# Hand-synchronised DLRM tower in raw Bass: pipelined three-layer CIN with table gathers, bf16 three-way splits, block-diagonal Gram stage and MLP head

A Trainium2 kernel in raw Bass, reviewed for correctness before it was run.

## The reference

~~~python
import numpy as np
import jax
import jax.numpy as jnp
def _softmax(x, axis=-1):
    return jax.nn.softmax(x, axis=axis)
def _gelu(x):
    return jax.nn.gelu(x, approximate=True)
def _silu(x):
    return jax.nn.silu(x)
def _sigmoid(x):
    return jax.nn.sigmoid(x)
def _layernorm(x, axis=-1, eps=1e-05):
    m = jnp.mean(x, axis=axis, keepdims=True)
    v = jnp.var(x, axis=axis, keepdims=True)
    return (x - m) / jnp.sqrt(v + eps)
def _scatter_add(tgt, idx, src, axis=0):
    return tgt.at[idx].add(src)
def _segment_sum(src, seg, n):
    return jax.ops.segment_sum(src, seg, n)
kernel_name = 'mk_dlrm_tower_d1_rec_r8_dc53af'
def setup_inputs(seed: int=0):
    np.random.seed(seed)
    _w = jnp.asarray
    def _rec_inputs():
        import jax
        import jax.numpy as jnp
        _tk = jax.random.key(seed)
        dense_ctx = jax.random.normal(jax.random.fold_in(_tk, 190), (2048, 16), jnp.float32)
        ids = jnp.stack([jax.random.randint(jax.random.fold_in(_tk, 200 + f), (2048,), 0, v, jnp.int32) for f, v in enumerate([125000, 125000, 125000, 1250, 12500, 1250, 12500, 125000, 125000, 1000, 125000, 1250, 12500, 125000, 125000, 125000, 125000, 12500, 12500, 1000, 125000, 12500, 125000, 1000])], axis=1)
        tbl_0 = 0.05 * jax.random.normal(jax.random.fold_in(_tk, 500 + 0), (125000, 16), jnp.float32)
        tbl_1 = 0.05 * jax.random.normal(jax.random.fold_in(_tk, 500 + 1), (125000, 16), jnp.float32)
        tbl_2 = 0.05 * jax.random.normal(jax.random.fold_in(_tk, 500 + 2), (125000, 16), jnp.float32)
        tbl_3 = 0.05 * jax.random.normal(jax.random.fold_in(_tk, 500 + 3), (1250, 16), jnp.float32)
        tbl_4 = 0.05 * jax.random.normal(jax.random.fold_in(_tk, 500 + 4), (12500, 16), jnp.float32)
        tbl_5 = 0.05 * jax.random.normal(jax.random.fold_in(_tk, 500 + 5), (1250, 16), jnp.float32)
        tbl_6 = 0.05 * jax.random.normal(jax.random.fold_in(_tk, 500 + 6), (12500, 16), jnp.float32)
        tbl_7 = 0.05 * jax.random.normal(jax.random.fold_in(_tk, 500 + 7), (125000, 16), jnp.float32)
        tbl_8 = 0.05 * jax.random.normal(jax.random.fold_in(_tk, 500 + 8), (125000, 16), jnp.float32)
        tbl_9 = 0.05 * jax.random.normal(jax.random.fold_in(_tk, 500 + 9), (1000, 16), jnp.float32)
        tbl_10 = 0.05 * jax.random.normal(jax.random.fold_in(_tk, 500 + 10), (125000, 16), jnp.float32)
        tbl_11 = 0.05 * jax.random.normal(jax.random.fold_in(_tk, 500 + 11), (1250, 16), jnp.float32)
        tbl_12 = 0.05 * jax.random.normal(jax.random.fold_in(_tk, 500 + 12), (12500, 16), jnp.float32)
        tbl_13 = 0.05 * jax.random.normal(jax.random.fold_in(_tk, 500 + 13), (125000, 16), jnp.float32)
        tbl_14 = 0.05 * jax.random.normal(jax.random.fold_in(_tk, 500 + 14), (125000, 16), jnp.float32)
        tbl_15 = 0.05 * jax.random.normal(jax.random.fold_in(_tk, 500 + 15), (125000, 16), jnp.float32)
        tbl_16 = 0.05 * jax.random.normal(jax.random.fold_in(_tk, 500 + 16), (125000, 16), jnp.float32)
        tbl_17 = 0.05 * jax.random.normal(jax.random.fold_in(_tk, 500 + 17), (12500, 16), jnp.float32)
        tbl_18 = 0.05 * jax.random.normal(jax.random.fold_in(_tk, 500 + 18), (12500, 16), jnp.float32)
        tbl_19 = 0.05 * jax.random.normal(jax.random.fold_in(_tk, 500 + 19), (1000, 16), jnp.float32)
        tbl_20 = 0.05 * jax.random.normal(jax.random.fold_in(_tk, 500 + 20), (125000, 16), jnp.float32)
        tbl_21 = 0.05 * jax.random.normal(jax.random.fold_in(_tk, 500 + 21), (12500, 16), jnp.float32)
        tbl_22 = 0.05 * jax.random.normal(jax.random.fold_in(_tk, 500 + 22), (125000, 16), jnp.float32)
        tbl_23 = 0.05 * jax.random.normal(jax.random.fold_in(_tk, 500 + 23), (1000, 16), jnp.float32)
        _rk = jax.random.fold_in(_tk, 7)
        W_top1 = 0.0693375 * jax.random.normal(jax.random.fold_in(_tk, 801), (208, 512), jnp.float32)
        W_top2 = 0.0441942 * jax.random.normal(jax.random.fold_in(_tk, 802), (512, 256), jnp.float32)
        W_top3 = 0.0625 * jax.random.normal(jax.random.fold_in(_tk, 803), (256, 1), jnp.float32)
        b_top1 = jnp.zeros((512,), jnp.float32)
        b_top2 = jnp.zeros((256,), jnp.float32)
        return (dense_ctx, ids, tbl_0, tbl_1, tbl_2, tbl_3, tbl_4, tbl_5, tbl_6, tbl_7, tbl_8, tbl_9, tbl_10, tbl_11, tbl_12, tbl_13, tbl_14, tbl_15, tbl_16, tbl_17, tbl_18, tbl_19, tbl_20, tbl_21, tbl_22, tbl_23, W_top1, b_top1, W_top2, b_top2, W_top3)
    dense_ctx, ids, tbl_0, tbl_1, tbl_2, tbl_3, tbl_4, tbl_5, tbl_6, tbl_7, tbl_8, tbl_9, tbl_10, tbl_11, tbl_12, tbl_13, tbl_14, tbl_15, tbl_16, tbl_17, tbl_18, tbl_19, tbl_20, tbl_21, tbl_22, tbl_23, W_top1, b_top1, W_top2, b_top2, W_top3 = _rec_inputs()
    def _L0_rec_setup():
        import jax, jax.numpy as jnp
        import numpy as np
        B, F, D = (512, 24, 16)
        LAYER_SIZES = [64, 64, 64]
        def _cin_forward(X0, Ws):
            F_ = X0.shape[1]
            Xk = X0
            outs = []
            for W in Ws:
                H_prev = Xk.shape[1]
                Wr = W.reshape(F_, H_prev, W.shape[1])
                Xk = jnp.einsum('bfd,bhd,fho->bod', X0, Xk, Wr)
                outs.append(Xk.sum(axis=2))
            return jnp.concatenate(outs, axis=1)
        key = jax.random.key(seed)
        k0, k1, k2, k3 = jax.random.split(key, 4)
        X0 = jax.random.normal(k0, (B, F, D), dtype=jnp.float32)
        prev = F
        Ws = []
        for k, h in zip((k1, k2, k3), LAYER_SIZES):
            Ws.append(jax.random.normal(k, (prev * F, h), dtype=jnp.float32) * 0.01)
            prev = h
        return {'X0': X0, 'W0': Ws[0], 'W1': Ws[1], 'W2': Ws[2]}
    _L0_rec_all = _L0_rec_setup()
    _L0_rec_in = {k: v for k, v in _L0_rec_all.items() if k in ('W0', 'W1', 'W2')}
    del _L0_rec_all
    return {'dense_ctx': dense_ctx, 'ids': ids, 'tbl_0': tbl_0, 'tbl_1': tbl_1, 'tbl_2': tbl_2, 'tbl_3': tbl_3, 'tbl_4': tbl_4, 'tbl_5': tbl_5, 'tbl_6': tbl_6, 'tbl_7': tbl_7, 'tbl_8': tbl_8, 'tbl_9': tbl_9, 'tbl_10': tbl_10, 'tbl_11': tbl_11, 'tbl_12': tbl_12, 'tbl_13': tbl_13, 'tbl_14': tbl_14, 'tbl_15': tbl_15, 'tbl_16': tbl_16, 'tbl_17': tbl_17, 'tbl_18': tbl_18, 'tbl_19': tbl_19, 'tbl_20': tbl_20, 'tbl_21': tbl_21, 'tbl_22': tbl_22, 'tbl_23': tbl_23, 'W_top1': W_top1, 'b_top1': b_top1, 'W_top2': W_top2, 'b_top2': b_top2, 'W_top3': W_top3, 'L0_rec_W0': _L0_rec_in['W0'], 'L0_rec_W1': _L0_rec_in['W1'], 'L0_rec_W2': _L0_rec_in['W2']}
def reference(dense_ctx, ids, tbl_0, tbl_1, tbl_2, tbl_3, tbl_4, tbl_5, tbl_6, tbl_7, tbl_8, tbl_9, tbl_10, tbl_11, tbl_12, tbl_13, tbl_14, tbl_15, tbl_16, tbl_17, tbl_18, tbl_19, tbl_20, tbl_21, tbl_22, tbl_23, W_top1, b_top1, W_top2, b_top2, W_top3, L0_rec_W0, L0_rec_W1, L0_rec_W2):
    import jax
    import jax.numpy as jnp
    def _L0_rec_ref(X0, W0, W1, W2):
        import jax, jax.numpy as jnp
        import numpy as np
        B, F, D = (512, 24, 16)
        LAYER_SIZES = [64, 64, 64]
        def _cin_forward(X0, Ws):
            F_ = X0.shape[1]
            Xk = X0
            outs = []
            for W in Ws:
                H_prev = Xk.shape[1]
                Wr = W.reshape(F_, H_prev, W.shape[1])
                Xk = jnp.einsum('bfd,bhd,fho->bod', X0, Xk, Wr)
                outs.append(Xk.sum(axis=2))
            return jnp.concatenate(outs, axis=1)
        return _cin_forward(X0, (W0, W1, W2))
    e = jnp.stack([tbl_0[ids[:, 0]], tbl_1[ids[:, 1]], tbl_2[ids[:, 2]], tbl_3[ids[:, 3]], tbl_4[ids[:, 4]], tbl_5[ids[:, 5]], tbl_6[ids[:, 6]], tbl_7[ids[:, 7]], tbl_8[ids[:, 8]], tbl_9[ids[:, 9]], tbl_10[ids[:, 10]], tbl_11[ids[:, 11]], tbl_12[ids[:, 12]], tbl_13[ids[:, 13]], tbl_14[ids[:, 14]], tbl_15[ids[:, 15]], tbl_16[ids[:, 16]], tbl_17[ids[:, 17]], tbl_18[ids[:, 18]], tbl_19[ids[:, 19]], tbl_20[ids[:, 20]], tbl_21[ids[:, 21]], tbl_22[ids[:, 22]], tbl_23[ids[:, 23]]], axis=1)
    z = _L0_rec_ref(e, L0_rec_W0, L0_rec_W1, L0_rec_W2)
    z = z.reshape(z.shape[0], -1)
    h = jnp.concatenate([z, dense_ctx], axis=1)
    h = jnp.maximum(h @ W_top1 + b_top1, 0.0)
    h = jnp.maximum(h @ W_top2 + b_top2, 0.0)
    y = h @ W_top3
    return y
_drawn_inputs = setup_inputs
def setup_inputs(seed=0):
    import zlib
    import numpy as np
    out = dict(_drawn_inputs(seed))
    spreads = {'b_top1': (0.0, 0.1), 'b_top2': (0.0, 0.1)}
    factors = {'tbl_0': 8.0,
     'tbl_1': 8.0,
     'tbl_2': 8.0,
     'tbl_3': 8.0,
     'tbl_4': 8.0,
     'tbl_5': 8.0,
     'tbl_6': 8.0,
     'tbl_7': 8.0,
     'tbl_8': 8.0,
     'tbl_9': 8.0,
     'tbl_10': 8.0,
     'tbl_11': 8.0,
     'tbl_12': 8.0,
     'tbl_13': 8.0,
     'tbl_14': 8.0,
     'tbl_15': 8.0,
     'tbl_16': 8.0,
     'tbl_17': 8.0,
     'tbl_18': 8.0,
     'tbl_19': 8.0,
     'tbl_20': 8.0,
     'tbl_21': 8.0,
     'tbl_22': 8.0,
     'tbl_23': 8.0,
     'L0_rec_W0': 8.0,
     'L0_rec_W1': 8.0,
     'L0_rec_W2': 8.0}
    for name, (base, spread) in spreads.items():
        noise = np.random.default_rng([zlib.crc32(name.encode()), seed]).standard_normal(out[name].shape)
        drawn = base * np.exp(spread * noise) if base else spread * noise
        out[name] = jnp.asarray(drawn.astype(out[name].dtype))
    for name, factor in factors.items():
        out[name] = (out[name] * factor).astype(out[name].dtype)
    return out
~~~

## The kernel

A first version; none has passed the check yet.

The kernel gathers 24 embedding rows per sample, splits them into three bf16 parts and transposes them, so that 0/1 selection matmuls can spread fields across partitions at nearly fp32 precision. The batch runs as 32 pairs of 64 samples through a three-deep software pipeline: CIN layer 0 over unordered field pairs, layer 1 over 12 chunks, and layer 2 folded into a per-sample Gram matrix against a block-diagonal copy of x0. All five engines run their own loops and are ordered only by counting semaphores. The tail applies W2 to the stored Gram matrices and runs the MLP, reusing `prod`, `x1`, `diag` and `x2` as scratch.

~~~python
from contextlib import ExitStack
import concourse.bass as bass
from concourse import mybir
F32 = mybir.dt.float32
BF16 = mybir.dt.bfloat16
I32 = mybir.dt.int32
U32 = mybir.dt.uint32
ALU = mybir.AluOpType
ACT = mybir.ActivationFunctionType
AX = mybir.AxisListType
B, F, D, H, DENSE = 2048, 24, 16, 64, 16
T1, T2 = 512, 256
TB = 128
TILES = B // TB
PAIRS = 2 * TILES
PB = TB // 2
COLS = PB * D
BLK = COLS // 2
BB = BLK // D
CH = COLS // 128
CB = 128 // D
PARTS = 3
KX = PARTS * F
SH = F // 2 + 1
SHC = 5
L0_ROWS = [SHC * F, SHC * F, 2 * F + F // 2]
FC = F // 2
GF = F + 1
HALFB = B // 2
FC_STEPS = FC // 2
def spread_schedule():
    a = [("two", 0, i) for i in range(FC_STEPS)]
    b = [("two", 1, i) for i in range(FC_STEPS)]
    s = [("one", i) for i in range(3)]
    full = [("rep",), a[0], a[1], s[0], a[2], a[3], s[1], a[4], a[5], s[2]] + b
    return full, [("rep",)] + s, a + b
FULL, FIRST, LAST = spread_schedule()
PER_SLOT = len(FULL) - 1
NZ = 4
class Slot:
    def __init__(self, q, r, number=None):
        self.q, self.r = q, r
        n = number
        self.one = n is None or n < PAIRS
        self.two = n is None or 1 <= n <= PAIRS
        self.gram = n is None or 2 <= n
        self.steps = FULL if self.one and self.two else FIRST if self.one else LAST if self.two else []
        self.split = n != 0 and (r % 2 == 0 or n == 1) and (n is None or n <= PAIRS - 4)
        self.turn = r % 2 == 1 and (n is None or n <= PAIRS - 3)
        self.number = n
        self.done = 0 if n == 0 else q * PER_SLOT - (PER_SLOT - 3)
    def nth(self, pos):
        return self.done + (pos + 1 if self.steps is LAST else pos)
    def nth_of(self, *step):
        return self.nth(self.steps.index(step))
def slots(engine):
    yield Slot(0, 0, 0)
    yield Slot(1, 1, 1)
    with engine.Fori(0, (PAIRS - 4) // 4) as i:
        for j in range(4):
            yield Slot(i * 4 + (2 + j), (2 + j) % 4)
    for n in range(PAIRS - 2, PAIRS + 2):
        yield Slot(n, n % 4, n)
def tower(nc, x):
    with ExitStack() as ctx:
        def sb(name, shape, dt=F32):
            return ctx.enter_context(nc.sbuf_tensor(name, shape, dt))
        def sem(name):
            return ctx.enter_context(nc.semaphore(name))
        w0a = sb("w0a", [SHC * F, 3, H])
        w0b = sb("w0b", [SHC * F, 3, H])
        w1 = sb("w1", [128, FC, H])
        w2 = sb("w2", [128, F, H])
        wt1a = sb("wt1a", [2 * H, T1])
        wt1b = sb("wt1b", [H + DENSE, T1])
        wt2 = sb("wt2", [128, T1 // 128, T2])
        wt3 = sb("wt3", [128, T2 // 128])
        bt1 = sb("bt1", [128, T1 // 128])
        bt2 = sb("bt2", [128, T2 // 128])
        spread_two = sb("spread_two", [KX, FC, 128], BF16)
        spread_one = sb("spread_one", [KX, 4, SHC * F], BF16)
        collect = sb("collect", [KX, F], BF16)
        ident = sb("ident", [128, 128], BF16)
        fold = sb("fold", [128, H])
        own_row = sb("own_row", [128, CB])
        idx = sb("idx", [128, 2, F], I32)
        emb = sb("emb", [TB, 2, F, D])
        rest = sb("rest", [TB, F, D])
        parts = sb("parts", [TB, D, PARTS, F], BF16)
        x0s = sb("x0s", [KX, 2, TB * D], BF16)
        rep = sb("rep", [SHC * F, COLS])
        prod = sb("prod", [128, NZ, 2, BLK])
        x1 = sb("x1", [128, 2, COLS])
        x2 = sb("x2", [128, COLS])
        x2t = sb("x2t", [128, CH, H])
        x0t = sb("x0t", [128, 2, CH, F])
        diag = sb("diag", [128, 2, CH, CB, GF])
        sum1 = sb("sum1", [128, PAIRS * BB])
        gram = sb("gram", [128, GF, HALFB])
        z12 = prod[:, 0:2].rearrange("p a b c -> p (a b c)")
        z0d = prod[:, 2:4].rearrange("p a b c -> p (a b c)")[0:H + DENSE]
        h1 = [x1[:].rearrange("p a c -> p (a c)"),
              diag[:].rearrange("p a c b f -> p (a c b f)")[:, 0:4 * 512]]
        h2 = [rep_tail[:, 0:1024] for rep_tail in (x2, sb("h2b", [128, 1024]))]
        y = sb("y", [1, B])
        ps = [ctx.enter_context(nc.psum_tensor(f"spread{i}", [128, 2, BLK], F32)) for i in range(2)]
        acc1 = ctx.enter_context(nc.psum_tensor("acc1", [128, BLK], F32))
        acc2 = ctx.enter_context(nc.psum_tensor("acc2", [128, BLK], F32))
        misc = [ctx.enter_context(nc.psum_tensor(f"misc{i}", [128, BLK], F32)) for i in range(2)]
        weights_in = sem("weights_in")
        ids_in = [sem(f"ids_in{i}") for i in range(2)]
        gathered = [sem(f"gathered{i}") for i in range(2)]
        dense_in = sem("dense_in")
        stored = sem("stored")
        w0_zeroed, w0_summed = sem("w0_zeroed"), sem("w0_summed")
        diag_ones = sem("diag_ones")
        hi_done, rest_done, mid_done, lo_done = sem("hi_done"), sem("rest_done"), sem("mid_done"), sem("lo_done")
        turned, turn_copied = sem("turned"), sem("turn_copied")
        rep_spread, rep_copied = sem("rep_spread"), sem("rep_copied")
        spread = sem("spread")
        multiplied = sem("multiplied")
        contracted = sem("contracted")
        acc1_summed, x1_copied, x2_copied = sem("acc1_summed"), sem("x1_copied"), sem("x2_copied")
        x0t_ready, x0t_copied = sem("x0t_ready"), sem("x0t_copied")
        diag_done = sem("diag_done")
        x2t_ready, x2t_copied = sem("x2t_ready"), sem("x2t_copied")
        gram_ready, gram_copied = sem("gram_ready"), sem("gram_copied")
        out2_ready, z_copied = sem("out2_ready"), sem("z_copied")
        mm1_ready, h1_done = sem("mm1_ready"), sem("h1_done")
        mm2_ready, h2_done = sem("mm2_ready"), sem("h2_done")
        mm3_ready, y_done = sem("mm3_ready"), sem("y_done")
        loads = [
            (ident[:, :], x["ident"]), (spread_one[:, :, :], x["spread_one"]), (spread_two[:, :, :], x["spread_two"]),
            (collect[:, :], x["collect"]), (fold[:, :], x["fold"]), (own_row[:, :], x["own_row"]),
        ]
        w0s = x["w0_lower"].shape[0]
        loads += [(w0a[0:SHC * F, c, :], x["w0_upper"][c * SHC * F:(c + 1) * SHC * F, :]) for c in range(2)]
        loads += [(w0a[0:L0_ROWS[2], 2, :], x["w0_upper"][2 * SHC * F:w0s + F, :])]
        loads += [(w0b[F:SHC * F, 0, :], x["w0_lower"][0:(SHC - 1) * F, :]),
                  (w0b[0:SHC * F, 1, :], x["w0_lower"][(SHC - 1) * F:(2 * SHC - 1) * F, :]),
                  (w0b[0:L0_ROWS[2], 2, :], x["w0_lower"][(2 * SHC - 1) * F:w0s, :])]
        loads += [(w1[:, :, :], x["w1"].rearrange("(c p) o -> p c o", p=128))]
        loads += [(w2[H * s:H * s + H, :, :], x["w2"].rearrange("(f h) o -> h f o", h=H)) for s in range(2)]
        loads += [(wt1a[:, :], x["wt1"][H:3 * H, :]), (wt1b[0:H, :], x["wt1"][0:H, :]),
                  (wt1b[H:H + DENSE, :], x["wt1"][3 * H:3 * H + DENSE, :]),
                  (wt2[:, :, :], x["wt2"].rearrange("(c p) n -> p c n", p=128)),
                  (wt3[:, :], x["wt3"]), (bt1[:, :], x["bt1"]), (bt2[:, :], x["bt2"])]
        ALL_LOADED = 16 * len(loads)
        def gathers_of(tile):
            return 16 * F * (tile // 2 + 1)
        block = ctx.enter_context(nc.Block())
        @block.sync
        def _(sp):
            for t in range(2):
                sp.dma_start(idx[:, t, :], x["ids"][t * TB:(t + 1) * TB, :]).then_inc(ids_in[t], 16)
            for dst, src in loads:
                sp.dma_start(dst, src).then_inc(weights_in, 16)
            with sp.Fori(0, TILES // 2 - 1) as i:
                for s in range(2):
                    sp.wait_ge(gathered[s], i * (16 * F) + 16 * F)
                    sp.dma_start(idx[:, s, :], x["ids"][bass.ds(i * (2 * TB) + (2 + s) * TB, TB), :])\
                      .then_inc(ids_in[s], 16)
            sp.wait_ge(contracted, PER_SLOT * (PAIRS - 1) + 3 + len(LAST))
            sp.dma_start(z0d[H:H + DENSE, :], x["dense_t"]).then_inc(dense_in, 16)
            sp.wait_ge(y_done, 4)
            sp.dma_start(x["out"].rearrange("b a -> a b"), y[:, :]).then_inc(stored, 16)
            sp.wait_ge(stored, 16)
        @block.gpsimd
        def _(pool):
            def gather(s, first, last):
                for f in range(first, last):
                    nc.gpsimd.indirect_dma_start(
                        out=emb[:, s, f, :], out_offset=None, in_=x["tables"][f],
                        in_offset=bass.IndirectOffsetOnAxis(ap=idx[:, s, f:f + 1].bitcast(U32), axis=0),
                    ).then_inc(gathered[s], 16)
            def diagonals(slot):
                q, s = slot.q, (slot.r - 1) % 2
                pool.wait_ge(x0t_copied, q)
                if slot.gram and slot.number != 2:
                    pool.wait_ge(gram_ready, q * 2 - 4)
                nc.gpsimd.tensor_tensor(
                    diag[:, s, :, :, 0:F], x0t[:, s, :, :].unsqueeze(2).broadcast_to([128, CH, CB, F]),
                    own_row[:, :].unsqueeze(1).unsqueeze(3).broadcast_to([128, CH, CB, F]), ALU.mult,
                ).then_inc(diag_done, 1)
            for s in range(2):
                pool.wait_ge(ids_in[s], 16)
                gather(s, 0, F)
            pool.wait_ge(weights_in, ALL_LOADED)
            for s in range(2):
                nc.gpsimd.tensor_copy(diag[:, s, :, :, F],
                                      own_row[:, :].unsqueeze(1).broadcast_to([128, CH, CB])).then_inc(diag_ones, 1)
            def slot_work(slot, fetch):
                s, half = slot.r // 2, slot.r % 2
                if fetch and half == 0:
                    if slot.number is None:
                        ids_value, rest_value = fetch
                    else:
                        t = slot.q // 2
                        ids_value, rest_value = 16 * ((t + 2) // 2 + 1), t + 1
                    pool.wait_ge(ids_in[s], ids_value)
                    pool.wait_ge(rest_done, rest_value)
                if slot.two:
                    diagonals(slot)
                if fetch:
                    gather(s, half * F // 2, (half + 1) * F // 2)
            slot_work(Slot(0, 0, 0), True)
            slot_work(Slot(1, 1, 1), True)
            with pool.Fori(0, (PAIRS - 8) // 4) as i:
                for j in range(4):
                    t0 = 1 + j // 2
                    slot_work(Slot(i * 4 + (2 + j), (2 + j) % 4),
                              (i * 16 + 16 * ((t0 + 2) // 2 + 1), i * 2 + (t0 + 1)))
            for n in range(PAIRS - 6, PAIRS + 1):
                slot_work(Slot(n, n % 4, n), n < PAIRS - 4)
        @block.scalar
        def _(act):
            copy = ACT.Copy
            def split_hi(s, gathered_value, turned_value):
                act.wait_ge(gathered[s], gathered_value)
                if turned_value is not None:
                    act.wait_ge(turned, turned_value)
                nc.scalar.activation(parts[:, :, 0, :].rearrange("p d f -> p f d"), emb[:, s, :, :], copy)\
                    .then_inc(hi_done, 1)
            def split_mid(rest_value):
                act.wait_ge(rest_done, rest_value)
                nc.scalar.activation(parts[:, :, 1, :].rearrange("p d f -> p f d"), rest[:, :, :], copy)\
                    .then_inc(mid_done, 1)
            def copy_turned(s, g, value):
                act.wait_ge(turned, value)
                nc.scalar.activation(
                    x0s[:, s, :].rearrange("k (b d) -> k d b", d=D)[:, g * 8:g * 8 + 8, :],
                    misc[g][0:KX, :].bitcast(BF16).rearrange("k (d b) -> k d b", b=TB), copy,
                ).then_inc(turn_copied, 1)
            def copy_rep(q):
                act.wait_ge(rep_spread, q + 1)
                nc.scalar.activation(rep[:, :], ps[0][0:SHC * F].rearrange("p a c -> p (a c)"), copy)\
                    .then_inc(rep_copied, 1)
            def copy_x1(slot):
                act.wait_ge(acc1_summed, slot.q + 1)
                for blk in range(2):
                    for half in range(2):
                        c = nc.scalar.activation(x1[H * half:H * half + H, slot.r % 2, blk * BLK:(blk + 1) * BLK],
                                                 acc1[H * blk:H * blk + H, :], copy)
                c.then_inc(x1_copied, 1)
            def copy_x2(slot, blk):
                act.wait_ge(contracted, slot.nth_of("two", blk, FC_STEPS - 1))
                nc.scalar.activation(x2[:, blk * BLK:(blk + 1) * BLK], acc2[:, :], copy).then_inc(x2_copied, 1)
            def copy_gram(slot, part):
                q = slot.q
                act.wait_ge(gram_ready, q * 2 + (part - 3))
                cols = 2 * CB
                first = (q - 2) * (HALFB // PAIRS) + part * cols
                nc.scalar.activation(
                    gram[:, :, bass.ds(first, cols)].rearrange("p f (c b) -> p c b f", c=2),
                    misc[part][:, 0:2 * CB * GF].rearrange("p (c b f) -> p c b f", c=2, f=GF), copy,
                ).then_inc(gram_copied, 1)
            def slot_work(slot, gathered_value):
                q, r = slot.q, slot.r
                if slot.one:
                    copy_rep(q)
                tile_s = (1 if slot.number == 1 else r // 2 + 1) % 2
                if slot.split:
                    T = 1 if slot.number == 1 else None
                    split_hi(tile_s, gathered_value, 2 if T else q + 2)
                if slot.two:
                    act.wait_ge(x0t_ready, q)
                    if slot.number is None or slot.number > 2:
                        act.wait_ge(diag_done, q - 2)
                    nc.scalar.activation(x0t[:, (r - 1) % 2, :, :], misc[0][:, 0:CH * F].rearrange("p (c f) -> p c f", f=F),
                                         copy).then_inc(x0t_copied, 1)
                if slot.gram:
                    act.wait_ge(x2t_ready, q - 1)
                    nc.scalar.activation(x2t[:, :, :], misc[1][:, :].rearrange("p (c o) -> p c o", o=H), copy)\
                        .then_inc(x2t_copied, 1)
                    copy_gram(slot, 0)
                if slot.split:
                    split_mid(2 if slot.number == 1 else T_of(slot))
                if slot.gram:
                    copy_gram(slot, 1)
                if slot.two:
                    copy_x2(slot, 0)
                if slot.turn:
                    copy_turned(((r + 1) // 2) % 2, 0, q + 2)
                    copy_turned(((r + 1) // 2) % 2, 1, q + 3)
                if slot.one:
                    copy_x1(slot)
                if slot.two:
                    copy_x2(slot, 1)
            def T_of(slot):
                return slot.half + 2 if slot.half is not None else slot.q // 2 + 2
            split_hi(0, gathers_of(0), None)
            split_mid(1)
            copy_turned(0, 0, 1)
            copy_turned(0, 1, 2)
            for n in (0, 1):
                slot = Slot(n, n, n)
                slot.half = None
                slot_work(slot, gathers_of(1))
            with act.Fori(0, (PAIRS - 4) // 4) as i:
                for j in range(4):
                    slot = Slot(i * 4 + (2 + j), (2 + j) % 4)
                    slot.half = i * 2 + (1 + j // 2)
                    slot_work(slot, i * (16 * F) + 16 * F * ((2 + j // 2) // 2 + 1))
            for n in range(PAIRS - 2, PAIRS + 2):
                slot = Slot(n, n % 4, n)
                slot.half = None
                slot_work(slot, None)
            act.wait_ge(contracted, PER_SLOT * (PAIRS - 1) + 3 + len(LAST))
            z0v = z0d[0:H, :].rearrange("p (q k b) -> p k q b", k=2, b=BB)
            for k in range(2):
                nc.scalar.activation(z0v[:, k], sum1[H * k:H * k + H, :].rearrange("p (q b) -> p q b", b=BB), copy)
            act.wait_ge(gram_copied, 2 * PAIRS)
            zv = z12.rearrange("p (c k b) -> p k c b", k=2, b=CB)
            for k in range(2):
                last = nc.scalar.activation(zv[0:H, k], gram[H * k:H * k + H, F, :].rearrange("p (c b) -> p c b", b=CB), copy)
            last.then_inc(z_copied, 1)
            for n in range(2):
                act.wait_ge(out2_ready, n + 1)
                for k in range(2):
                    last = nc.scalar.activation(
                        zv[H:2 * H, k, n * 64:(n + 1) * 64],
                        misc[n][H * k:H * k + H, :].rearrange("p (c b) -> p c b", b=CB), copy)
                last.then_inc(z_copied, 1)
            act.wait_ge(weights_in, ALL_LOADED)
            for nb in range(4):
                for m in range(T1 // 128):
                    n = nb * (T1 // 128) + m
                    act.wait_ge(mm1_ready, n + 1)
                    if m == 0 and nb >= 2:
                        act.wait_ge(mm2_ready, 2 * (nb - 1))
                    nc.scalar.activation(h1[nb % 2][:, m * 512:(m + 1) * 512], ps[n % 2][:, 0, :], ACT.Relu,
                                         bias=bt1[:, m:m + 1]).then_inc(h1_done, 1)
        @block.vector
        def _(dve):
            def split_rest(s, hi_value):
                dve.wait_ge(hi_done, hi_value)
                nc.vector.tensor_tensor(rest[:, :, :], emb[:, s, :, :], parts[:, :, 0, :].rearrange("p d f -> p f d"),
                                        ALU.subtract).then_inc(rest_done, 1)
            def split_lo(mid_value):
                dve.wait_ge(mid_done, mid_value)
                nc.vector.tensor_tensor(parts[:, :, 2, :].rearrange("p d f -> p f d"), rest[:, :, :],
                                        parts[:, :, 1, :].rearrange("p d f -> p f d"), ALU.subtract)\
                    .then_inc(lo_done, 1)
            def product(slot, pos, step):
                nth = slot.nth(pos)
                dve.wait_ge(spread, nth)
                back = 3 if pos <= 3 and slot.steps is FULL else NZ
                if slot.number is None or nth - back > 0:
                    dve.wait_ge(contracted, nth - back)
                src, dst = ps[pos % 2], prod[:, pos % NZ]
                if step[0] == "one":
                    if step[1] == 0:
                        dve.wait_ge(rep_copied, slot.q + 1)
                    rows = L0_ROWS[step[1]]
                    nc.vector.tensor_tensor(dst[0:rows].rearrange("p a c -> p (a c)"), src[0:rows].rearrange("p a c -> p (a c)"),
                                            rep[0:rows, :], ALU.mult).then_inc(multiplied, 1)
                else:
                    _, blk, i = step
                    if i == 0 and blk == 0:
                        dve.wait_ge(x1_copied, slot.q)
                    xx = x1[:, (slot.r - 1) % 2, blk * BLK:(blk + 1) * BLK].unsqueeze(1).broadcast_to([128, 2, BLK])
                    nc.vector.tensor_tensor(dst, src[:, :, :], xx, ALU.mult).then_inc(multiplied, 1)
            def sum_x1(slot):
                dve.wait_ge(contracted, slot.nth_of("one", 2))
                nc.vector.tensor_reduce(sum1[:, bass.ds(slot.q * BB, BB)], acc1[:, :].rearrange("p (b d) -> p b d", d=D),
                                        AX.X, ALU.add).then_inc(acc1_summed, 1)
            def slot_work(slot):
                T = None
                for pos, step in enumerate(slot.steps):
                    product(slot, pos, step) if step[0] != "rep" else None
                    if slot.split and pos == 3:
                        split_rest(slot.split_s, slot.split_value)
                    if slot.split and pos == 7:
                        split_lo(slot.split_value)
                    if slot.one and pos == (10 if slot.steps is FULL else 3):
                        sum_x1(slot)
            nc.vector.memset(w0b[0:F, 0, :], 0.0).then_inc(w0_zeroed, 1)
            dve.wait_ge(weights_in, ALL_LOADED)
            dve.wait_ge(w0_zeroed, 1)
            nc.vector.tensor_tensor(w0a[:, 0:2, :], w0a[:, 0:2, :], w0b[:, 0:2, :], ALU.add).then_inc(w0_summed, 1)
            nc.vector.tensor_tensor(w0a[0:L0_ROWS[2], 2, :], w0a[0:L0_ROWS[2], 2, :], w0b[0:L0_ROWS[2], 2, :], ALU.add)\
                .then_inc(w0_summed, 1)
            split_rest(0, 1)
            split_lo(1)
            for n in (0, 1):
                slot = Slot(n, n, n)
                slot.split_s, slot.split_value = 1, 2
                slot_work(slot)
            with dve.Fori(0, (PAIRS - 4) // 4) as i:
                for j in range(4):
                    slot = Slot(i * 4 + (2 + j), (2 + j) % 4)
                    slot.split_s = (j // 2) % 2
                    slot.split_value = i * 2 + (3 + j // 2)
                    slot_work(slot)
            for n in range(PAIRS - 2, PAIRS + 2):
                slot_work(Slot(n, n % 4, n))
            for nb in range(4):
                for m in range(2):
                    n = 2 * nb + m
                    dve.wait_ge(mm2_ready, n + 1)
                    if nb >= 2:
                        dve.wait_ge(mm3_ready, nb - 1)
                    nc.vector.tensor_scalar(h2[nb % 2][:, m * 512:(m + 1) * 512], misc[m][:, :], bt2[:, m:m + 1], 0.0,
                                            ALU.add, ALU.max).then_inc(h2_done, 1)
                dve.wait_ge(mm3_ready, nb + 1)
                nc.vector.tensor_copy(y[:, nb * 512:(nb + 1) * 512], (acc1 if nb % 2 == 0 else acc2)[0:1, :])\
                    .then_inc(y_done, 1)
        @block.tensor
        def _(pe):
            def turn(s_group, value):
                g = s_group
                if g == 0:
                    pe.wait_ge(lo_done, value)
                dst = misc[g][0:KX, :].bitcast(BF16)
                for k in range(8):
                    m = nc.tensor.transpose(dst[:, k * TB:(k + 1) * TB],
                                            parts[:, g * 8 + k, :, :].rearrange("b p f -> b (p f)"), ident[:, :])
                m.then_inc(turned, 1)
            def spread_into(slot, pos):
                step = slot.steps[pos]
                if step[0] == "two":
                    _, blk, i = step
                    r = (slot.r - 1) % 4
                    base = (r % 2) * COLS + blk * BLK
                    for k in range(2):
                        m = nc.tensor.matmul(ps[pos % 2][:, k, :], spread_two[:, 2 * i + k, :],
                                             x0s[:, r // 2, base:base + BLK], start=True, stop=True)
                    m.then_inc(spread, 1)
                    return
                c = 0 if step[0] == "rep" else step[1] + 1
                rows = SHC * F if step[0] == "rep" else L0_ROWS[step[1]]
                base = (slot.r % 2) * COLS
                for blk in range(2):
                    m = nc.tensor.matmul(ps[pos % 2][0:rows, blk, :], spread_one[:, c, 0:rows],
                                         x0s[:, slot.r // 2, base + blk * BLK:base + (blk + 1) * BLK], start=True, stop=True)
                m.then_inc(rep_spread if step[0] == "rep" else spread, 1)
            def contract(slot, pos):
                step, z = slot.steps[pos], prod[:, pos % NZ]
                if step[0] == "one":
                    c, rows = step[1], L0_ROWS[step[1]]
                    if c == 0 and (slot.number is None or slot.number > 0):
                        pe.wait_ge(x1_copied, slot.q)
                    for blk in range(2):
                        m = nc.tensor.matmul(acc1[H * blk:H * blk + H, :], w0a[0:rows, c, :], z[0:rows, blk, :],
                                             start=c == 0, stop=c == 2)
                    m.then_inc(contracted, 1)
                    return
                _, blk, i = step
                if i == 0 and (blk == 1 or slot.number != 1):
                    pe.wait_ge(x2_copied, slot.q * 2 + (blk - 2))
                for k in range(2):
                    m = nc.tensor.matmul(acc2[H * k:H * k + H, :], w1[:, 2 * i + k, :], z[:, k, :],
                                         start=i == 0, stop=i == FC_STEPS - 1)
                m.then_inc(contracted, 1)
            def gram_before(slot):
                return slot.number >= PAIRS if slot.number is not None and slot.r % 2 == 0 else slot.r % 2 == 1 and slot.number != 1
            def collect_x0t(slot):
                r = (slot.r - 1) % 4
                if gram_before(slot):
                    pe.wait_ge(gram_copied, slot.q * 2 - 5)
                for c in range(CH):
                    base = (r % 2) * COLS + c * 128
                    m = nc.tensor.matmul(misc[0][:, c * F:(c + 1) * F], x0s[:, r // 2, base:base + 128], collect[:, :],
                                         start=True, stop=True)
                m.then_inc(x0t_ready, 1)
            def turn_x2(slot, blk):
                q = slot.q
                pe.wait_ge(x2_copied, q * 2 + (blk - 3))
                if blk == 0 and gram_before(slot):
                    pe.wait_ge(gram_copied, q * 2 - 4)
                half = CH // 2
                for c in range(blk * half, (blk + 1) * half):
                    m = nc.tensor.matmul(misc[1][:, c * H:(c + 1) * H], x2[:, c * 128:(c + 1) * 128], fold[:, :],
                                         start=True, stop=True)
                if blk == 1:
                    m.then_inc(x2t_ready, 1)
            def gram_of(slot, part):
                q, s = slot.q, slot.r % 2
                if part == 0:
                    pe.wait_ge(x2t_copied, q - 1)
                    pe.wait_ge(diag_done, q - 1)
                    if slot.two:
                        pe.wait_ge(x0t_copied, q)
                    else:
                        pe.wait_ge(gram_copied, q * 2 - 5)
                width = CB * GF
                for c in range(2):
                    for half in range(2):
                        ch = part * 4 + c * 2 + half
                        m = nc.tensor.matmul(misc[part][H * half:H * half + H, c * width:(c + 1) * width], x2t[:, ch, :],
                                             diag[:, s, ch, :, :].rearrange("p b f -> p (b f)"), start=True, stop=True)
                m.then_inc(gram_ready, 1)
            def slot_work(slot, after, lo_value):
                q = slot.q
                count = len(slot.steps)
                for pos in range(max(count, 1)):
                    if slot.steps:
                        step = slot.steps[pos]
                        if step[0] == "rep":
                            pe.wait_ge(rep_copied, q + 1)
                        else:
                            pe.wait_ge(multiplied, slot.nth(pos))
                        if pos + 2 < count:
                            spread_into(slot, pos + 2)
                        elif after.steps:
                            if pos + 2 == count and slot.turn:
                                pe.wait_ge(turn_copied, q + 3)
                            spread_into(after, pos + 2 - count)
                        if step[0] != "rep":
                            contract(slot, pos)
                    if pos == 0 and slot.two:
                        collect_x0t(slot)
                    if pos == 0 and slot.gram:
                        turn_x2(slot, 0)
                    if slot.gram and pos == (2 if count else 0):
                        turn_x2(slot, 1)
                    if slot.gram and pos == (0 if not count else 5 if slot.one else 3):
                        gram_of(slot, 0)
                    if slot.gram and pos == (0 if not count else 7 if slot.one else 4):
                        gram_of(slot, 1)
                    if slot.turn and pos == 9:
                        if slot.gram:
                            pe.wait_ge(gram_copied, q * 2 - 3)
                        else:
                            pe.wait_ge(x0t_copied, q)
                        turn(0, lo_value)
                    if slot.turn and pos == 10:
                        if slot.gram:
                            pe.wait_ge(gram_copied, q * 2 - 2)
                        turn(1, None)
            pe.wait_ge(weights_in, ALL_LOADED)
            turn(0, 1)
            turn(1, None)
            pe.wait_ge(turn_copied, 2)
            first, second = Slot(0, 0, 0), Slot(1, 1, 1)
            spread_into(first, 0)
            spread_into(first, 1)
            pe.wait_ge(w0_summed, 2)
            slot_work(first, second, None)
            slot_work(second, Slot(2, 2, 2), 2)
            with pe.Fori(0, (PAIRS - 4) // 4) as i:
                for j in range(4):
                    slot_work(Slot(i * 4 + (2 + j), (2 + j) % 4), Slot(i * 4 + (3 + j), (3 + j) % 4),
                              i * 2 + ((3 + j) // 2 + 1))
            for n in range(PAIRS - 2, PAIRS + 2):
                slot_work(Slot(n, n % 4, n), Slot(n + 1, (n + 1) % 4, n + 1), None)
            pe.wait_ge(gram_copied, 2 * PAIRS)
            for n in range(2):
                for f in range(F):
                    for k in range(2):
                        m = nc.tensor.matmul(misc[n][H * k:H * k + H, :], w2[H * k:H * k + H, f, :],
                                             gram[H * k:H * k + H, f, n * 512:(n + 1) * 512], start=f == 0, stop=f == F - 1)
                m.then_inc(out2_ready, 1)
            pe.wait_ge(dense_in, 16)
            def layer1(nb):
                pe.wait_ge(z_copied, 2 if nb < 2 else 3)
                cols = slice(nb * 512, (nb + 1) * 512)
                for m_ in range(4):
                    n = nb * 4 + m_
                    if n >= 2:
                        pe.wait_ge(h1_done, n - 1)
                    nc.tensor.matmul(ps[n % 2][:, 0, :], wt1a[:, m_ * 128:(m_ + 1) * 128], z12[:, cols], start=True, stop=False)
                    nc.tensor.matmul(ps[n % 2][:, 0, :], wt1b[:, m_ * 128:(m_ + 1) * 128], z0d[:, cols], start=False, stop=True)\
                        .then_inc(mm1_ready, 1)
            def layer2(nb):
                pe.wait_ge(h1_done, 4 * nb + 4)
                if nb == 0:
                    pe.wait_ge(z_copied, 3)
                else:
                    pe.wait_ge(h2_done, 2 * nb)
                for m_ in range(2):
                    for k in range(4):
                        m = nc.tensor.matmul(misc[m_][:, :], wt2[:, k, m_ * 128:(m_ + 1) * 128],
                                             h1[nb % 2][:, k * 512:(k + 1) * 512], start=k == 0, stop=k == 3)
                    m.then_inc(mm2_ready, 1)
            def layer3(nb):
                pe.wait_ge(h2_done, 2 * nb + 2)
                if nb >= 2:
                    pe.wait_ge(y_done, nb - 1)
                for k in range(2):
                    m = nc.tensor.matmul((acc1 if nb % 2 == 0 else acc2)[0:1, :], wt3[:, k:k + 1],
                                         h2[nb % 2][:, k * 512:(k + 1) * 512], start=k == 0, stop=k == 1)
                m.then_inc(mm3_ready, 1)
            layer1(0)
            for nb in range(4):
                if nb + 1 < 4:
                    layer1(nb + 1)
                layer2(nb)
                layer3(nb)
def selections(np):
    import ml_dtypes
    row_f = np.arange(KX) % F
    two = row_f[:, None, None] == (2 * np.arange(FC)[:, None] + np.arange(128)[None, :] // H)[None]
    m = np.arange(SHC * F)
    fields = [m % F] + [(m % F + SHC * c + m // F) % F for c in range(3)]
    one = np.stack([row_f[:, None] == f[None, :] for f in fields], axis=1)
    half = {"spread_two": two, "spread_one": one, "collect": row_f[:, None] == np.arange(F)[None, :], "ident": np.eye(128)}
    whole = {"fold": np.concatenate([np.eye(H)] * (128 // H)), "own_row": np.arange(128)[:, None] // D == np.arange(CB)[None, :]}
    return {n: np.ascontiguousarray(a.astype(ml_dtypes.bfloat16)) for n, a in half.items()} | {
        n: np.ascontiguousarray(a.astype(np.float32)) for n, a in whole.items()}
def unordered_pairs():
    upper, lower = [], []
    for k in range(SH):
        for f in range(F if k < SH - 1 else F // 2):
            g = (f + k) % F
            upper.append(f * F + g)
            if k:
                lower.append(g * F + f)
    return upper, lower
def kernel(**inputs):
    import numpy as np
    import concourse.bacc as bacc
    from concourse.bass_utils import run_bass_kernel_spmd
    upper, lower = unordered_pairs()
    w0 = np.asarray(inputs["L0_rec_W0"])
    arrays = {
        "dense_t": np.ascontiguousarray(np.asarray(inputs["dense_ctx"]).T), "ids": inputs["ids"],
        "w0_upper": np.ascontiguousarray(w0[upper]), "w0_lower": np.ascontiguousarray(w0[lower]),
        "w1": inputs["L0_rec_W1"], "w2": inputs["L0_rec_W2"], "wt1": inputs["W_top1"], "wt2": inputs["W_top2"],
        "wt3": inputs["W_top3"].reshape(-1, 128).T, "bt1": inputs["b_top1"].reshape(-1, 128).T,
        "bt2": inputs["b_top2"].reshape(-1, 128).T,
    } | {f"table{f}": inputs[f"tbl_{f}"] for f in range(F)}
    arrays = {n: np.ascontiguousarray(a) for n, a in arrays.items()} | selections(np)
    nc = bacc.Bacc("TRN2", target_bir_lowering=False, num_devices=1)
    aps = {n: nc.dram_tensor(f"in_{n}", a.shape, mybir.dt.from_np(a.dtype), kind="ExternalInput").ap()
           for n, a in arrays.items()}
    aps["tables"] = [aps.pop(f"table{f}") for f in range(F)]
    aps["out"] = nc.dram_tensor("out", (B, 1), F32, kind="ExternalOutput").ap()
    tower(nc, aps)
    r = run_bass_kernel_spmd(nc, [{f"in_{n}": a for n, a in arrays.items()}], core_ids=[0])
    return r.results[0]["out"]
~~~

## The check

The check is the build for the chip, then a run in the instruction-level simulator with its race detector on. The run must end, and the outputs must be finite and agree with the reference within bounds. The ways it can end:

A. it passes
B. a data race: two accesses to the same memory (SBUF, PSUM or DRAM) that nothing orders, a PSUM bank conflict among them
C. a semaphore race: a wait that different increments can meet, or an increment or clear that is not ordered with a wait and can change what the wait sees
D. deadlock or hang: instructions wait on each other for ever, whether the build finds the cycle, the simulator stops, or the run times out
E. NaN or inf turns up in an output or on the way
F. wrong values: finite, but they differ from the reference by more than the check allows
G. a read of memory that was never written or still holds another tile's data, or an access out of bounds
H. the build refuses the kernel: no space, an operand or instruction that the hardware rules do not allow, or a check of the builder such as low-precision accumulation
I. the chip stops the program with an error

## The review, before the run

Counts. FULL has 16 steps, so `PER_SLOT` is 15. Slot 0 contributes 3, slots 1–31 contribute 15 each and slot 32 contributes 12, which totals 480. SP and ACT wait for `PER_SLOT * (PAIRS - 1) + 3 + len(LAST)` = 480. Correct.

`ps` banks. PE refills `ps[pos % 2]` only after `multiplied` ≥ `slot.nth(pos)`, or after `rep_copied` for the rep step. Every step count (4, 16, 12) is even, so parity carries across slots.

`prod`. At pos 1–3 the previous user is pos+12 of the slot before, three products back, and `back = 3` covers it. Pos 4 follows the unused rep position and is over-waited. LAST needs exactly 4 back. The step from slot 0 to slot 1 gives contracted ≥ 1, 2, 3. Correct.

`rep`. Slot 1's rep is spread while slot 0's last product is still pending. ACT runs `copy_x1` of slot 0 before `copy_rep(1)`, and that copy needs `acc1_summed`, hence contracted ≥ 3. Safe.

`acc1`, `x1`. DVE sums, then ACT copies after `acc1_summed`, so the two never share the bank. PE restarts after `x1_copied` ≥ q. The two `x1` halves are protected because `sum_x1` follows all products of the earlier slot.

`acc2`, `x2`. The waits 2q-2 and 2q-1 match two copies per slot from slot 1. `turn_x2` waits 2q-3 and 2q-2. The overwriting copies wait for contractions that PE issues after `turn_x2`.

`misc` banks, the densest part:
- Odd slots follow a Gram, and `gram_before` waits 2q-5 and 2q-4.
- Even slots follow a turn, covered by `turn_copied` ≥ q+3 at pos 14.
- Slot 32 follows slot 31, which has no turn, and the `>= PAIRS` case handles it.
- Slot 33 has no x0t, so it waits `gram_copied` ≥ 61, which is slot 32's part 0.
- Turns wait 2q-3 and 2q-2. Slot 1 uses `x0t_copied` instead.

Splits and gathers. Tile 1 splits in slot 1, and tiles 2–15 split in slots 2, 4, …, 28. The `turned` waits q+2 give 4, 6, …, 30. `lo_done` reaches 16 at slot 28. `gathered` ends at 3072 = 384·8. Each gather wait needs every increment issued so far on its semaphore. The next gather into that half waits for `rest_done`, and the index reload waits for `gathered`.

`x0t`, `diag`. ACT waits `diag_done` ≥ q-2. Pool waits `gram_ready` ≥ 2q-4. PE waits `diag_done` ≥ q-1. The half-buffer parities agree.

Deadlock. DVE stops at pos 7 for `mid_done`, which sits behind ACT's `copy_gram(slot, 0)`. That copy needs PE only through pos 5, whose products are already issued. At pos 10 PE needs `copy_x2(slot, 0)`, which ACT runs before the turned copies. No cycle was found. In the tail, `layer1(2)` needs `mm2_ready` ≥ 2, which `layer2(0)` has already given.

Layouts. Upper and lower pair rows are 300 and 276, and the w0 slices match. The Gram column order agrees with `zv`, and `sum1` agrees with `z0v`. Partial-row products are read only over `L0_ROWS`. The two interleaved accumulations in one bank occupy different quadrants, which the Trainium skill's PSUM page says are independent.

Space. PSUM uses exactly 8 banks. SBUF adds to about 206,800 bytes per partition against roughly 212,990 usable according to the skill's SBUF page. It is tight but fits.

Numerics. Three bf16 parts recover fp32 closely, and the remaining matmuls are fp32.

Least trusted: `diag_ones` is incremented but nothing waits on it. PE reads column F of `diag` behind `diag_done` only. That semaphore is raised by a later Pool instruction. Each Q7 core takes instructions in order and completion needs all eight, so the later increment covers the earlier copies. The same style is used on ACT, where `c.then_inc(x1_copied, 1)` follows four copies. A detector that refused this inference would report a race.

Other doubts are the register-valued waits and offsets, and the many indirect DMAs in flight at the start.

A 0.67, B 0.10, C 0.03, D 0.04, E 0.01, F 0.04, G 0.02, H 0.08, I 0.01

Forecast: A.

## The result

The version passed the check.

## Why

One run is shown, and it passed. No earlier try and no run with a line left out is shown, so the rest is a trace of the code; every slip named below was not run.

**Counts.** `FULL` holds 16 steps, one of them the rep step, so `PER_SLOT` is 15. The contractions are 3 + 31 · 15 + 12 = 480, which is the value of `PER_SLOT * (PAIRS - 1) + 3 + len(LAST)`. The tail may therefore reuse `prod`, `x1` and `diag` once its waits are met.

**`x0s`.** Odd slots up to 29 turn the next tile into the other half, whose old tile, from slot 3 on, was last read one slot earlier. The transposes follow those reads in PE order, and ACT copies only after `turned`. The new half is first read by the next slot's rep spread, behind `pe.wait_ge(turn_copied, q + 3)`. Slot 1 needs 2 + 2 = 4 and slot 29 needs 32; both match. With `q + 2` the spread could read columns of d = 8 to 15 while ACT still writes them, because each copy fills eight values of d in every sample.

**`acc2`.** The second block starts after `pe.wait_ge(x2_copied, slot.q * 2 + (blk - 2))`, which is 1 in slot 1 for `blk` = 1. One less would let PE overwrite the bank while ACT copies the first block.

**`rep`.** In slot 0 the next rep is spread while the last product, which reads `rep`, may be unfinished. ACT runs `copy_x1` of slot 0 before `copy_rep(1)`. That copy waits on `acc1_summed`, which DVE raises after contraction 3. Moving `copy_rep` ahead of `copy_x1` would remove this order.

**`misc`.** One bank serves the x0 collect, the Gram part and the turn in succession. `pe.wait_ge(x2t_copied, q - 1)` already keeps Gram part 0 off the bank while ACT reads it, because ACT runs the x2t copy after the x0t copy; `pe.wait_ge(x0t_copied, q)` repeats that order. `pe.wait_ge(diag_done, q - 1)` gives PE the diagonals of the right pair; `q - 2` would let it read the buffer before Pool has filled it.

**Redundant waits.** Several waits repeat an order that already exists. `spread` for a product is issued after all contractions up to three steps earlier, so the `contracted` wait in `product` is already implied by PE order. The `gram_copied` wait in `collect_x0t` is likewise covered, because PE has already waited in the previous slot for an x2 copy that ACT runs after both Gram copies. An error in such a wait need not have become a fault.

**Order within an engine.** `diag_ones` is never awaited, and `c.then_inc(x1_copied, 1)` marks only the last of four copies. Both rest on a later instruction's completion covering earlier ones on the same engine. The race detector raised nothing on either.

**Numerics.** Three bf16 parts pass through 0/1 selection matmuls, and products and contractions are fp32. The outputs met the bounds.

The evidence does not settle how much error margin remains, nor which waits are needed.

## On a chip

No chip run is shown. The inference that the later `diag_done` covers the earlier column copies rests on the Trainium skill's GPSIMD page, where each core goes on to its next instruction after finishing its share and completion needs all eight cores. Actual timing and the many indirect DMAs in flight at the start rest on nothing shown.

## The review in hindsight

The review forecast A and was right. Two things back it: it turned the waits into numbers at the edges of the pipeline (slots 0, 1, 32 and 33), and it worked through the one unawaited semaphore, `diag_ones`, instead of counting it as a race. Its argument there, "Each Q7 core takes instructions in order and completion needs all eight", agrees with the detector's silence.

There are two real gaps. It never walked `x0s` as a buffer: who last reads the old tile, and what stops ACT from overwriting it. It met `turn_copied` only as a guard on the `misc` banks, though that wait also guards against a read of half-written columns. The chain of `parts` and `rest` through `hi_done`, `rest_done`, `mid_done` and `lo_done` is likewise not walked: only the `turned` values, the final `lo_done` count, the gather's wait on `rest_done` and DVE's stop for `mid_done` appear. Both come out safe in the code.

It also treated the `contracted` waits on `prod` and the `gram_copied` waits as the things that order their buffers. For `prod`, and for the `gram_copied` waits in `collect_x0t` and `turn_x2`, the order of work inside PE and ACT together with other waits already gives the same order, so those places carried less risk than the space given to them suggests. The `gram_copied` wait before `turn(0)` at `pos` 9 has no such backing, because PE waits for this slot's first x2 copy only at `pos` 10.

## What to carry to other kernels

In a hand-synchronised pipeline, work the wait formulas out with numbers at the first and last slots, where the step lists differ, as well as in the steady loop. For each wait, ask whether engine order and other waits already imply it; the waits with no such backing deserve the closest check. An unawaited semaphore that only compute instructions raise is not by itself a race: look for a later awaited increment, raised by a later compute instruction of the same engine, and check that its completion covers the same writes. That argument does not carry over as it stands to DMAs issued from one engine, whose completions are not in issue order, nor to an increment on a nop with no covering wait or drain before it.
